# A change to a kernel

A Trainium2 kernel in Tile for eight cores. Each change is traced through the code before it is run; then its result is given, and at the end why.

## The inputs

From the reference program:

~~~python
kernel_name = 'mk_pixart_seq_d2_seqx_r2_33bc91'
~~~

The reference program's inputs, by name, type and shape, before any split over the cores:

~~~text
x: bfloat16 [8, 512, 512]
ctx_1024: bfloat16 [8, 77, 512]
cond_1024: bfloat16 [8, 512]
L0_xcond_Wq: bfloat16 [512, 512]
L0_xcond_bq: bfloat16 [512]
L0_xcond_Wkv: bfloat16 [512, 1024]
L0_xcond_bkv: bfloat16 [1024]
L0_xcond_Wp: bfloat16 [512, 512]
L0_xcond_bp: bfloat16 [512]
L0_xcond_Wss_q: bfloat16 [512, 1024]
L0_xcond_bss_q: bfloat16 [1024]
L0_xcond_Wss_kv: bfloat16 [512, 1024]
L0_xcond_bss_kv: bfloat16 [1024]
L1_xcond_W_mod: bfloat16 [512, 3072]
L1_xcond_b_mod: bfloat16 [3072]
L1_xcond_W_qkv: bfloat16 [512, 1536]
L1_xcond_b_qkv: bfloat16 [1536]
L1_xcond_W_proj: bfloat16 [512, 512]
L1_xcond_b_proj: bfloat16 [512]
L1_xcond_W_qc: bfloat16 [512, 512]
L1_xcond_b_qc: bfloat16 [512]
L1_xcond_W_kvc: bfloat16 [512, 1024]
L1_xcond_b_kvc: bfloat16 [1024]
L1_xcond_W_cproj: bfloat16 [512, 512]
L1_xcond_b_cproj: bfloat16 [512]
L1_xcond_W_mlp1: bfloat16 [512, 2048]
L1_xcond_b_mlp1: bfloat16 [2048]
L1_xcond_W_mlp2: bfloat16 [2048, 512]
L1_xcond_b_mlp2: bfloat16 [512]
~~~

## The kernel

This version passes the check below.

~~~python
from concourse import mybir
import concourse.bass as bass
from concourse.masks import make_identity
from concourse.kernels.custom_comms.mesh import tile_mesh_alltoall_device, tile_mesh_allgather_device
F32 = mybir.dt.float32
BF = mybir.dt.bfloat16
AF = mybir.ActivationFunctionType
ALU = mybir.AluOpType
ALL = ("core_a", "core_b", "hbm")
GROUPS = [list(range(8))]
SCALE = 32 ** -0.5
def input_shard_spec():
    return {
        "x": (ALL, None, None),
        "ctx_1024": (ALL, None, None),
        "L0_xcond_Wss_q": (None, ALL),
        "L0_xcond_Wss_kv": (None, ALL),
        "L1_xcond_W_mod": (None, ALL),
    }
def run(*gens):
    for g in gens:
        for _ in g:
            pass
def interleave(a, na, b, nb):
    ia = ib = 0
    la = lb = True
    while la or lb:
        if la and (not lb or ia * nb <= ib * na):
            ia += 1
            la = next(a, StopIteration) is not StopIteration
        else:
            ib += 1
            lb = next(b, StopIteration) is not StopIteration
def take(gen, n):
    for _ in range(n):
        if next(gen, StopIteration) is StopIteration:
            return
        yield
def kernel(tc, ins, outs):
    with (
        tc.tile_pool(name="wt", bufs=1) as wt,
        tc.tile_pool(name="act", bufs=1) as act,
        tc.tile_pool(name="small", bufs=3) as sm,
        tc.tile_pool(name="pS", bufs=2, space=bass.MemoryType.PSUM) as pS,
        tc.tile_pool(name="pA", bufs=2, space=bass.MemoryType.PSUM) as pA,
    ):
        build(tc, tc.nc, ins, outs, wt, act, sm, pS, pA)
def build(tc, nc, ins, outs, wt, act, sm, pS, pA):
    V, S, G, T = nc.vector, nc.scalar, nc.gpsimd, nc.tensor
    def psA(shape=(128, 512), dt=F32, th="a"):
        return pA.tile(list(shape), dt, name="ps" + th, tag=th)
    def after(ld, ev):
        tc.add_manual_dep(ld.ins, ev.ins.name,
                          mybir.DependencyInfo(mybir.DependencyClass.Sync, mybir.DependencyReason.DATA), reason="load order")
    def urgent(gen, offset):
        while True:
            with tc.high_priority(offset=offset):
                if next(gen, StopIteration) is StopIteration:
                    return
            yield
    phase = tc.block(schedule_with_timeline_sim=True)
    phase.__enter__()
    W = {}
    def slot(name, shape):
        r, c = ins[name].shape
        n = 1
        for d in shape[1:]:
            n *= d
        t = wt.tile([128, r // 128 * c], BF, name="w_" + name)
        v = t[:, 0:n]
        if len(shape) == 3:
            v = v.rearrange("p (a b) -> p a b", b=shape[2])
        return v
    def loadw(name, q=nc.sync, gate=None):
        r, c = ins[name].shape
        t = slot(name, [128, r // 128, c])
        W[name] = t
        ld = q.dma_start(t, ins[name].rearrange("(k p) c -> p k c", p=128))
        if gate is not None:
            after(ld, gate)
        return t
    def order(later, earlier):
        tc.add_manual_dep(later.ins, earlier.ins.name,
                          mybir.DependencyInfo(mybir.DependencyClass.NoSync, mybir.DependencyReason.SCHED_ONLY),
                          reason="issue order")
    warm = act.tile([128, 1], F32, name="warm")
    V.memset(warm[:], 0.0)
    S.activation(warm[:], warm[:], AF.Exp)
    cond = act.tile([8, 512], BF, name="cond")
    nc.sync.dma_start(cond[:], ins["cond_1024"][:, :])
    wmod = loadw("L1_xcond_W_mod")
    wssq = loadw("L0_xcond_Wss_q")
    wsskv = loadw("L0_xcond_Wss_kv")
    ctx = act.tile([77, 512], BF, name="ctx")
    nc.sync.dma_start(ctx[:], ins["ctx_1024"][0])
    brows = [act.tile([24, 128], BF, name="brow0"), act.tile([68, 128], BF, name="brow1")]
    boff = {}
    def loadb(names, i, q, gate=None):
        o = 0
        for n in names:
            c = ins[n].shape[0] // 128
            ld = q.dma_start(brows[i][o:o + c, :], ins[n][:].rearrange("(c p) -> c p", p=128))
            if gate is not None:
                order(ld, gate)
            boff[n] = (i, o)
            o += c
    xin = [act.tile([128, 2, 512], BF, name="xin%d" % i) for i in range(2)]
    for i in range(2):
        nc.sync.dma_start(xin[i][:], ins["x"][0, 256 * i:256 * i + 256].rearrange("(t p) c -> p t c", p=128))
    ident = act.tile([128, 128], BF, name="ident")
    make_identity(nc, ident[:])
    mhalf = act.tile([128, 2], F32, name="mhalf")
    G.memset(mhalf[:], -0.5)
    ones = act.tile([128, 128], BF, name="ones")
    G.memset(ones[:], 1.0)
    loadb(["L0_xcond_bss_q", "L0_xcond_bss_kv", "L0_xcond_bq", "L1_xcond_b_qc"], 0, nc.gpsimd)
    cps = psA((128, 32), BF)
    for j in range(4):
        T.transpose(cps[:, j * 8:(j + 1) * 8], cond[:, j * 128:(j + 1) * 128], ident[0:8, 0:8])
    ce = act.tile([128, 32], F32, name="ce")
    ce_exp = S.activation(ce[:], cps[:], AF.Exp, scale=-1.0)
    loadb(["L0_xcond_bkv", "L1_xcond_b_mod", "L1_xcond_b_qkv", "L1_xcond_b_kvc", "L1_xcond_b_mlp1"], 1, nc.scalar, ce_exp)
    V.tensor_scalar_add(ce[:], ce[:], 1.0)
    V.reciprocal(ce[:], ce[:])
    cs = act.tile([128, 32], BF, name="cs")
    silu = V.tensor_tensor(out=cs[:], in0=cps[:], in1=ce[:], op=ALU.mult)
    mps = psA((128, 5, 8))
    for i in range(5):
        for k in range(4):
            w = (wssq[:, k, :], wsskv[:, k, :], wmod[:, k, 0:128], wmod[:, k, 128:256], wmod[:, k, 256:384])[i]
            lastm = T.matmul(mps[:, i, :], w, cs[:, k * 8:(k + 1) * 8], start=(k == 0), stop=(k == 3))
    msend = act.tile([128, 8, 5], F32, name="msend")
    sent = V.tensor_copy(msend[:].rearrange("p s i -> p i s"), mps[:])
    mrecv = act.tile([128, 8, 5], F32, name="mrecv")
    tile_mesh_alltoall_device(tc, mrecv[:], msend[:], replica_groups=GROUPS)
    loadw("L0_xcond_Wkv", gate=sent)
    loadw("L0_xcond_Wq", gate=sent)
    bb = {}
    def loadbb(n):
        bb[n] = act.tile([128, 512], BF, name="bb_" + n)
        after(nc.sync.dma_start(bb[n][:], ins[n][:].partition_broadcast(128)), sent)
    loadbb("L0_xcond_bp")
    loadw("L0_xcond_Wp", gate=sent)
    loadw("L1_xcond_W_qkv", gate=sent)
    loadbb("L1_xcond_b_proj")
    loadw("L1_xcond_W_proj", gate=sent)
    loadw("L1_xcond_W_kvc", gate=sent)
    loadw("L1_xcond_W_qc", gate=sent)
    loadbb("L1_xcond_b_cproj")
    loadw("L1_xcond_W_cproj", gate=sent)
    loadw("L1_xcond_W_mlp1", gate=sent)
    loadbb("L1_xcond_b_mlp2")
    loadw("L1_xcond_W_mlp2", gate=sent)
    wps = psA((128, 512), F32, "b")
    for k in range(24):
        wm = T.matmul(wps[:, 0:256], ones[:], wmod[:, 1, 0:256], start=True, stop=True)
        if k == 0:
            order(wm, lastm)
    bcols = [None, None]
    def bias_columns(i):
        n = brows[i].shape[0]
        ps = psA((128, n), BF)
        T.transpose(ps[:], brows[i][:], ident[0:n, 0:n])
        bcols[i] = act.tile([128, n], F32, name="bcol%d" % i)
        V.tensor_copy(bcols[i][:], ps[:])
    def bc(n, j, w=1):
        i, o = boff[n]
        return bcols[i][:, o + j:o + j + w]
    def evac(out, ps, eng, sc=None, bi=None):
        if eng == "v":
            if sc is None and bi is None:
                V.tensor_copy(out, ps)
            elif sc is None:
                V.tensor_scalar_add(out, ps, bi)
            else:
                V.tensor_scalar(out=out, in0=ps, scalar1=sc, scalar2=bi, op0=ALU.mult, op1=ALU.add)
        else:
            if bi is None:
                S.copy(out, ps)
            elif sc is None:
                S.activation(out, ps, AF.Identity, bias=bi)
            else:
                S.activation(out, ps, AF.Identity, bias=bi, scale=sc)
    def ln(xts, P, eps, outs_, late=None):
        n = len(xts)
        mv = sm.tile([128, n, 2], F32, name="mv%d" % n)
        for t in range(n):
            st = sm.tile([128, 6], F32, name="st")
            bn = V.bn_stats(st[:P], xts[t])
            if late is not None:
                order(bn, late)
            V.bn_aggr(mv[:P, t, :], st[:P])
        rs = sm.tile([128, n], F32, name="rs%d" % n)
        V.tensor_scalar_add(rs[:P], mv[:P, :, 1], eps)
        G.tensor_tensor(out=rs[:P], in0=rs[:P], in1=mhalf[:P, 0:n], op=ALU.pow)
        for t in range(n):
            V.tensor_scalar(out=outs_[t], in0=xts[t], scalar1=mv[:P, t, 0:1], scalar2=rs[:P, t:t + 1],
                            op0=ALU.subtract, op1=ALU.mult)
    def transposed(h, nt, P, name, engs, th, sc=None, bi=None, bufs=1):
        o = act.tile([128, 4, nt * P], BF, name=name, bufs=bufs)
        for j in range(4):
            ps = psA((128, nt * P), BF, th)
            for t in range(nt):
                T.transpose(ps[:, t * P:(t + 1) * P], h[:P, t, j * 128:(j + 1) * 128], ident[:P, :P])
            evac(o[:, j, :], ps[:], engs[j % len(engs)], sc and sc(j), bi and bi(j))
        return o
    def proj_T(w, c0, src, n, bias, out, engs, th, js=range(4)):
        for j in js:
            ps = psA((128, n), F32, th)
            for k in range(4):
                T.matmul(ps[:], w[:, k, c0 + j * 128:c0 + (j + 1) * 128], src[:, k, :], start=(k == 0), stop=(k == 3))
            evac(out[:, j, :], ps[:], engs[j % len(engs)], None, bias(j))
            yield
    def value_tile(name, kts):
        o = act.tile([128, kts, 16, 33], BF, name=name)
        G.memset(o[:, :, :, 32:33], 1.0)
        return o
    def values(w, c0, src, t, P, o, kt, eng, th):
        ps = psA((128, 512), F32, th)
        for k in range(4):
            T.matmul(ps[:P], src[:, k, t * P:(t + 1) * P], w[:, k, c0:c0 + 512], start=(k == 0), stop=(k == 3))
        evac(o[:P, kt, :, 0:32], ps[:P].rearrange("p (h d) -> p h d", d=32), eng)
    def half_tile(name, bufs=2):
        return act.tile([128, 4, 256], BF, name=name, bufs=bufs)
    inv = act.tile([128, 6, 4, 8], F32, name="inv")
    class Attention:
        def __init__(self, n, qT, kT, va, kts, P, vbias, engs, th, safe):
            self.n, self.qT, self.kT, self.va, self.kts, self.P = n, qT, kT, va, kts, P
            self.vbias, self.engs, self.th, self.safe = vbias, engs, th, safe
            self.pt = {}
            self.aT = half_tile("aT", 3)
            self.after = None
        def pt_tile(self, g, pr, k0, w):
            self.pt[g, pr, k0] = act.tile([128, 2, w, 256], BF, name="PT%d" % w, bufs=14 if w == 2 else 6)
            return self.pt[g, pr, k0]
        def weights(self, g, pr, k0):
            P, w = self.P, min(self.kts, 2)
            PT = self.pt_tile(g, pr, k0, w)
            s = pS.tile([128, 2, 2, 256], F32, name="s")
            for kk in range(w):
                for i in range(2):
                    h = pr * 2 + i
                    self.score = T.matmul(s[:P, i, kk, :], self.kT[32 * h:32 * h + 32, g, (k0 + kk) * P:(k0 + kk + 1) * P],
                             self.qT[32 * h:32 * h + 32, g, :], start=True, stop=True)
            self.last = S.activation(PT[:P], s[:P, :, 0:w, :], AF.Exp, scale=SCALE)
            if self.after is not None:
                order(self.last, self.after)
                self.after = None
        def weights_safe(self, g, pr):
            P, w, n = self.P, min(self.kts, 2), self.P * self.kts
            PTs = [self.pt_tile(g, pr, k0, w) for k0 in range(0, self.kts, 2)]
            for i in range(2):
                h = pr * 2 + i
                for qi in range(2):
                    s = pS.tile([128, 512], F32, name="s")
                    T.matmul(s[:, 0:n], self.qT[32 * h:32 * h + 32, g, qi * 128:(qi + 1) * 128],
                             self.kT[32 * h:32 * h + 32, g, 0:n], start=True, stop=True)
                    m = sm.tile([128, 1], F32, name="m")
                    V.reduce_max(m[:], s[:, 0:n], axis=mybir.AxisListType.X)
                    V.tensor_scalar_mul(m[:], m[:], -SCALE)
                    pq = act.tile([128, 512], BF, name="yo1", bufs=2)
                    S.activation(pq[:, 0:n], s[:, 0:n], AF.Exp, scale=SCALE, bias=m[:])
                    for kt in range(self.kts):
                        ps = psA((128, 128), BF, self.th)
                        T.transpose(ps[:P], pq[:, kt * P:(kt + 1) * P], ident[:])
                        V.tensor_copy(PTs[kt // 2][:P, i, kt % 2, qi * 128:(qi + 1) * 128], ps[:P])
        def weigh(self, g, pr):
            P = self.P
            if pr == 0:
                self.av = psA((128, 2, 4, 33), F32, self.th)
            av = self.av
            for i in range(2):
                for qi in range(2):
                    for kt in range(self.kts):
                        mm = T.matmul(av[:, qi, 2 * pr + i, :], self.pt[g, pr, kt // 2 * 2][:P, i, kt % 2, qi * 128:(qi + 1) * 128],
                                 self.va[:P, kt, 4 * g + 2 * pr + i, :], start=(kt == 0), stop=(kt == self.kts - 1))
                        if i + qi + kt == 0 and not self.safe:
                            order(mm, self.score)
            if pr == 1:
                r = inv[:, self.n, g, :].rearrange("p (q h) -> p q h", q=2)
                V.reciprocal(r, av[:, :, :, 32])
                ob = sm.tile([128, 2, 128], BF, name="ob")
                V.tensor_tensor(out=ob[:].rearrange("p q (h d) -> p q h d", d=32), in0=av[:, :, :, 0:32],
                                in1=r.unsqueeze(3).to_broadcast([128, 2, 4, 32]), op=ALU.mult)
                ps = psA((128, 256), BF, self.th)
                for qi in range(2):
                    T.transpose(ps[:, qi * 128:(qi + 1) * 128], ob[:, qi, :], ident[:])
                evac(self.aT[:, g, :], ps[:], self.engs[g % len(self.engs)], None, self.vbias(g))
        def early(self, k0):
            for g in range(4):
                for pr in range(2):
                    self.weights(g, pr, k0)
                    yield
        def rest(self, k0s):
            prev = None
            for g in range(4):
                for pr in range(2):
                    if self.safe:
                        self.weights_safe(g, pr)
                    else:
                        for k0 in k0s:
                            self.weights(g, pr, k0)
                    yield
                    if prev is not None:
                        self.weigh(*prev)
                        yield
                    prev = (g, pr)
            self.weigh(*prev)
            yield
    marks = {}
    def post(aT, w, bias, xin_, x, hx, th, acts, eps=1e-6):
        for t in range(2):
            ps = psA((128, 512), F32, th)
            T.matmul(ps[:], ident[:], bias[:], start=True, stop=False)
            for k in range(4):
                T.matmul(ps[:], aT[:, k, t * 128:(t + 1) * 128], w[:, k, :], start=False, stop=(k == 3))
            rs = sm.tile([128, 1], F32, name="rs", bufs=6)
            if acts:
                ssum = sm.tile([128, 1], F32, name="sum")
                nm = sm.tile([128, 1], F32, name="nm", bufs=6)
                ssq = sm.tile([128, 1], F32, name="ssq")
                V.scalar_tensor_tensor(out=x[:, t, :], in0=ps[:], scalar=1.0, in1=xin_[:, t, :], op0=ALU.mult, op1=ALU.add,
                                       accum_out=ssum[:])
                V.tensor_scalar_mul(nm[:], ssum[:], -1.0 / 512)
                junk = act.tile([128, 512], BF, name="junk")
                S.activation(junk[:], x[:, t, :], AF.Square, bias=nm[:], accum_out=ssq[:])
                V.tensor_scalar(out=rs[:], in0=ssq[:], scalar1=1.0 / 512, scalar2=eps, op0=ALU.mult, op1=ALU.add)
            else:
                V.tensor_tensor(out=x[:, t, :], in0=ps[:], in1=xin_[:, t, :], op=ALU.add)
                mv = sm.tile([128, 2], F32, name="mv", bufs=6)
                st = sm.tile([128, 6], F32, name="st")
                V.bn_stats(st[:], x[:, t, :])
                V.bn_aggr(mv[:], st[:])
                V.tensor_scalar_add(rs[:], mv[:, 1:2], eps)
                nm = sm.tile([128, 1], F32, name="nm", bufs=6)
                V.tensor_scalar_mul(nm[:], mv[:, 0:1], -1.0)
            marks["pow"] = G.tensor_tensor(out=rs[:], in0=rs[:], in1=mhalf[:, 0:1], op=ALU.pow)
            marks["norm%d" % t] = (V, G)[t].tensor_scalar(out=hx[:, t, :], in0=x[:, t, :], scalar1=nm[:], scalar2=rs[:],
                                                          op0=ALU.add, op1=ALU.mult)
            yield
    mod_kv = act.tile([128, 8], F32, name="mod_kv")
    mod_q = act.tile([128, 8], F32, name="mod_q")
    mod_m = act.tile([128, 24], F32, name="mod_m")
    def modulations():
        bias_columns(0)
        V.tensor_tensor(out=mod_kv[:], in0=mrecv[:, :, 1], in1=bc("L0_xcond_bss_kv", 0, 8), op=ALU.add)
        V.tensor_scalar_add(mod_kv[:, 0:4], mod_kv[:, 0:4], 1.0)
        V.tensor_tensor(out=mod_q[:], in0=mrecv[:, :, 0], in1=bc("L0_xcond_bss_q", 0, 8), op=ALU.add)
        V.tensor_scalar_add(mod_q[:, 0:4], mod_q[:, 0:4], 1.0)
    def modulations_m():
        V.tensor_tensor(out=mod_m[:].rearrange("p (r i) -> p r i", i=3), in0=mrecv[:, :, 2:5],
                        in1=bc("L1_xcond_b_mod", 0, 24).rearrange("p (r i) -> p r i", i=3), op=ALU.add)
        V.tensor_scalar_add(mod_m[:, 4:8], mod_m[:, 4:8], 1.0)
        V.tensor_scalar_add(mod_m[:, 16:20], mod_m[:, 16:20], 1.0)
    gates = {}
    def gate_bcast(c0, name, th):
        ps = psA((128, 512), F32, th)
        for j in range(4):
            dg = sm.tile([128, 128], BF, name="dg")
            V.tensor_scalar_mul(dg[:], ident[:], mod_m[:, c0 + j:c0 + j + 1])
            T.matmul(ps[:, j * 128:(j + 1) * 128], ones[:], dg[:], start=True, stop=True)
        gates[name] = act.tile([128, 512], BF, name=name)
        V.tensor_copy(gates[name][:], ps[:])
    def fold_a():
        for k in range(4):
            f = G.tensor_tensor(out=W["L1_xcond_W_proj"][:, k, :], in0=W["L1_xcond_W_proj"][:, k, :], in1=gates["gate_a"][:], op=ALU.mult)
            order(f, marks["pow"])
    def fold_m(th):
        gate_bcast(20, "gate_m", th)
        yield
    def verdict():
        x = inv[:].rearrange("p a g h -> p (a g h)")
        ext = sm.tile([128, 2], F32, name="ext")
        order(V.reduce_max(ext[:, 0:1], x, axis=mybir.AxisListType.X), marks["norm0"])
        V.tensor_reduce(out=ext[:, 1:2], in_=x, op=ALU.min, axis=mybir.AxisListType.X)
        V.tensor_scalar(out=ext[:, 0:1], in0=ext[:, 0:1], scalar1=1e28, scalar2=None, op0=ALU.is_le)
        V.tensor_scalar(out=ext[:, 1:2], in0=ext[:, 1:2], scalar1=1e-34, scalar2=None, op0=ALU.is_ge)
        bad = sm.tile([128, 1], F32, name="bad")
        V.tensor_tensor(out=bad[:], in0=ext[:, 0:1], in1=ext[:, 1:2], op=ALU.mult)
        V.tensor_scalar(out=bad[:], in0=bad[:], scalar1=-1.0, scalar2=1.0, op0=ALU.mult, op1=ALU.add)
        return bad
    def decide(flags):
        s = sm.tile([128, 1], BF, name="fsum")
        order(V.reduce_max(s[:], flags, axis=mybir.AxisListType.X), marks["v"])
        ps = psA((128, 1), F32, "a")
        T.matmul(ps[:], ones[:], s[:], start=True, stop=True)
        fl = act.tile([128, 1], mybir.dt.int32, name="flag")
        V.tensor_scalar(out=fl[:], in0=ps[:], scalar1=0.5, scalar2=None, op0=ALU.is_ge)
        return nc.values_load(fl[0:1, 0:1], min_val=0, max_val=1)
    def forward(safe):
        h1 = act.tile([128, 1, 512], BF, name="h1")
        ln([ctx[:]], 77, 1e-5, [h1[:77, 0, :]], late=None if safe else sent)
        hxs = []
        for i in range(2):
            hx = act.tile([128, 2, 512], BF, name="hx", bufs=3)
            ln([xin[i][:, t, :] for t in range(2)], 128, 1e-5, [hx[:, t, :] for t in range(2)],
               late=None if safe else sent)
            hxs.append(hx)
        if not safe:
            modulations()
        c1T = transposed(h1, 1, 77, "c1T", "vs", "a", lambda j: mod_kv[:, j:j + 1], lambda j: mod_kv[:, 4 + j:5 + j])
        kT0 = act.tile([128, 4, 77], BF, name="kT0")
        va0 = value_tile("va0", 1)
        q0 = [half_tile("qT") for _ in range(2)]
        wkv, wq, wp, wqkv = W["L0_xcond_Wkv"], W["L0_xcond_Wq"], W["L0_xcond_Wp"], W["L1_xcond_W_qkv"]
        wproj, wkvc, wqc, wcproj = (W["L1_xcond_W_" + n] for n in ("proj", "kvc", "qc", "cproj"))
        wm1, wm2 = W["L1_xcond_W_mlp1"], W["L1_xcond_W_mlp2"]
        def queries0(i, th):
            xqT = transposed(hxs[i], 2, 128, "xT", "vs", th, lambda j: mod_q[:, j:j + 1], lambda j: mod_q[:, 4 + j:5 + j], bufs=2)
            yield
            yield from proj_T(wq, 0, xqT, 256, lambda j: bc("L0_xcond_bq", j), q0[i], "vs", th)
        if not safe:
            bias_columns(1)
        run(proj_T(wkv, 0, c1T, 77, lambda j: bc("L0_xcond_bkv", j), kT0, "vs", "a"))
        run(queries0(0, "b"))
        values(wkv, 512, c1T, 0, 77, va0, 0, "s", "a")
        x = [act.tile([128, 2, 512], F32, name="x", bufs=2) for _ in range(2)]
        if not safe:
            modulations_m()
        kT1 = act.tile([128, 4, 512], BF, name="kT1")
        va1 = value_tile("va1", 4)
        q1 = [half_tile("qT1") for _ in range(2)]
        def cross0(i, th):
            return Attention(i, q0[i], kT0, va0, 1, 77, lambda j: bc("L0_xcond_bkv", 4 + j), "v", th, safe)
        def qkv(i, aT, th):
            hx = act.tile([128, 2, 512], BF, name="hx", bufs=3)
            yield from urgent(post(aT, wp, bb["L0_xcond_bp"], xin[i], x[i], hx, th, acts=True), 400 if i else 0)
            xT = transposed(hx, 2, 128, "xT", "vs", th, lambda j: mod_m[:, 4 + j:5 + j], lambda j: mod_m[:, j:j + 1], bufs=2)
            yield
            for j in range(4):
                yield from proj_T(wqkv, 512, xT, 256, lambda j: bc("L1_xcond_b_qkv", 4 + j), kT1[:, :, 256 * i:256 * i + 256], "v", th, [j])
                yield from proj_T(wqkv, 0, xT, 256, lambda j: bc("L1_xcond_b_qkv", j), q1[i], "v", th, [j])
            for t in range(2):
                values(wqkv, 1024, xT, t, 128, va1, 2 * i + t, "v", th)
                yield
        att0 = [cross0(0, "a"), cross0(1, "a")]
        interleave(att0[0].rest([0]), 16, queries0(1, "b"), 5)
        if not safe:
            gate_bcast(8, "gate_a", "b")
            G.tensor_tensor(out=bb["L1_xcond_b_proj"][:], in0=bb["L1_xcond_b_proj"][:], in1=gates["gate_a"][:], op=ALU.mult)
        interleave(att0[1].rest([0]), 16, qkv(0, att0[0].aT, "b"), 15)
        att1 = [Attention(2 + i, q1[i], kT1, va1, 4, 128, lambda j: bc("L1_xcond_b_qkv", 8 + j), "v", "a", safe) for i in range(2)]
        kT2 = act.tile([128, 4, 77], BF, name="kT2")
        va2 = value_tile("va2", 1)
        def context2(th):
            h2 = act.tile([128, 1, 512], BF, name="h1")
            ln([ctx[:]], 77, 1e-6, [h2[:77, 0, :]])
            yield
            c2T = transposed(h2, 1, 77, "c1T", "v", th)
            yield
            yield from proj_T(wkvc, 0, c2T, 77, lambda j: bc("L1_xcond_b_kvc", j), kT2, "v", th)
            values(wkvc, 512, c2T, 0, 77, va2, 0, "v", th)
            yield
            if not safe:
                yield from fold_m(th)
        if safe:
            run(qkv(1, att0[1].aT, "a"), context2("b"), att1[0].rest([]), att1[1].rest([]))
        else:
            def early_context():
                yield from att1[0].early(0)
                yield from context2("b")
            interleave(early_context(), 14, qkv(1, att0[1].aT, "a"), 15)
            fold_a()
            run(att1[0].rest([2]))
        last = [None, None]
        gelus = [None, None]
        hx3 = [None, None]
        def after_self(i, th):
            hx = act.tile([128, 2, 512], BF, name="hx", bufs=3)
            yield from post(att1[i].aT, wproj, bb["L1_xcond_b_proj"], x[i], x[i], hx, th, acts=i == 1)
            xT = transposed(hx, 2, 128, "xT", "vs" if i else "v", th, bufs=2)
            yield
            q2 = half_tile("qT")
            yield from proj_T(wqc, 0, xT, 256, lambda j: bc("L1_xcond_b_qc", j), q2, "v", th)
            a2 = Attention(4 + i, q2, kT2, va2, 1, 77, lambda j: bc("L1_xcond_b_kvc", 4 + j), "v", th, safe)
            if i == 1 and not safe:
                while gelus[0] is None:
                    yield
                a2.after = gelus[0]
            yield from a2.rest([0])
            last[i] = None if safe else a2.last
            hx3[i] = act.tile([128, 2, 512], BF, name="hx", bufs=3)
            yield from post(a2.aT, wcproj, bb["L1_xcond_b_cproj"], x[i], x[i], hx3[i], th, acts=True)
        def mlp(i, th):
            xT = transposed(hx3[i], 2, 128, "xTm", "vs", th, lambda j: mod_m[:, 16 + j:17 + j], lambda j: mod_m[:, 12 + j:13 + j], bufs=2)
            yield
            flag = None
            for t in range(2):
                hT = slot(("L0_xcond_Wkv", "L0_xcond_Wq", "L0_xcond_Wp", "L1_xcond_W_qc")[2 * i + t], [128, 16, 128])
                for m in range(16):
                    ps = psA((128, 128), F32, "ab"[m % 2] if i else th)
                    for k in range(4):
                        T.matmul(ps[:], wm1[:, k, m * 128:(m + 1) * 128], xT[:, k, t * 128:(t + 1) * 128], start=(k == 0), stop=(k == 3))
                    g = S.activation(hT[:, m, :], ps[:], AF.Gelu_apprx_tanh, bias=bc("L1_xcond_b_mlp1", m))
                    if m == 0 and t == 0 and not safe:
                        order(g, att1[1].last if i == 0 else last[1])
                    yield
                if t == 1:
                    gelus[i] = g
                r0 = i * 256 + t * 128
                ncol = 2 if i == 1 and t == 1 else 1
                w = 512 // ncol
                for c in range(ncol):
                    cc = slice(c * w, c * w + w)
                    ex = 2 if i == 1 and t == 0 else 0
                    ps = psA((128, w), F32, th)
                    T.matmul(ps[:], ident[:], bb["L1_xcond_b_mlp2"][:, cc], start=True, stop=False)
                    for m in range(16):
                        T.matmul(ps[:], hT[:, m, :], wm2[:, m, cc], start=False, stop=(m == 15))
                        if m % 4 == 3:
                            yield
                    yo = act.tile([128, w + ex], BF, name="yo%d" % (ncol + ex), bufs=2 - ex // 2)
                    yg = act.tile([128, 512], F32, name="yg", bufs=2)
                    V.tensor_tensor(out=yg[:, 0:w], in0=ps[:], in1=gates["gate_m"][:, cc], op=ALU.mult)
                    marks["v"] = V.tensor_tensor(out=yo[:, 0:w], in0=yg[:, 0:w], in1=x[i][:, t, cc], op=ALU.add)
                    if ex:
                        if safe:
                            V.memset(yo[:, w:w + ex], 0.0)
                        else:
                            V.tensor_copy(yo[:, w:w + ex], verdict()[:].to_broadcast([128, 2]))
                    if ncol == 2 and c == 0:
                        every = slot("L1_xcond_W_kvc", [128, 8, w])
                    elif t == 0:
                        every = slot("L1_xcond_W_qkv", [128, 8, w + ex])
                    else:
                        every = act.tile([128, 8, w], BF, name="every%d" % ncol)[:]
                    tile_mesh_allgather_device(tc, every, yo[:], "R p f -> S p R f", replica_groups=GROUPS)
                    nc.sync.dma_start(outs[0][:, r0:r0 + 128, cc].rearrange("b p f -> p b f"), every[:, :, 0:w])
                    if ex and not safe:
                        flag = act.tile([128, 8], BF, name="flags")
                        G.tensor_copy(flag[:], every[:, :, w])
                    yield
            return flag
        if safe:
            for i in range(2):
                run(after_self(i, "a"), mlp(i, "b"))
            return None
        r, f = att1[1].rest([0, 2]), urgent(after_self(0, "b"), 300)
        interleave(take(r, 10), 10, take(f, 7), 7)
        interleave(take(r, 1), 1, take(f, 16), 16)
        interleave(r, 5, f, 3)
        interleave(urgent(after_self(1, "a"), 500), 30, mlp(0, "b"), 45)
        flag = []
        def second():
            flag.append((yield from mlp(1, "b")))
        run(second())
        return decide(flag[0][:])
    flag = forward(False)
    phase.__exit__(None, None, None)
    with tc.If(flag > 0):
        for n in ("L0_xcond_Wkv", "L0_xcond_Wq", "L0_xcond_Wp", "L1_xcond_W_qkv", "L1_xcond_W_kvc", "L1_xcond_W_qc"):
            loadw(n)
        forward(True)
~~~

## The check

Each version is built for the chip and then run in the instruction-level simulator with its race detector on. The run must end, and the outputs must be finite and agree with the reference within bounds. A version can fail by a data race, a semaphore race, a deadlock, NaN or inf, wrong values, a read of memory that it has not written, or a refusal by the build. The simulator fills memory that was never written with NaN and refuses most reads of bytes that still belong to an earlier tile. Tile gives a tile its slot at its first write; tiles of one tag take their slots in the order in which the code first writes them, while other ready work may be reordered; a deadlock over slots is found when the kernel is built. The race detector takes semaphore waits and drains, with what follows from them, as order. Queue order serves between TensorE's matmuls and transposes, except in the row-tile case below; on another engine it does not order a compute instruction's write after an earlier compute instruction's read, whatever the distance. It also counts as data races, when nothing orders them, two engines on one PSUM bank and 32-partition quadrant, reads included; two matmuls from different row tiles of one tiling mode into one bank and quadrant; and two Pool instructions in which different Q7 cores both read or both write the same 16 partitions, the cores being counted from each operand's start partition. A wait on an engine's compute instruction covers its earlier compute instructions. Most reads of SBUF or PSUM bytes last written under another tensor's name are refused, padding included.

## Change 1, to the kernel above

~~~diff
--- before.py
+++ after.py
@@ -31,6 +31,9 @@
         else:
             ib += 1
             lb = next(b, StopIteration) is not StopIteration
+def seq(*gens):
+    for g in gens:
+        yield from g
 def take(gen, n):
     for _ in range(n):
         if next(gen, StopIteration) is StopIteration:
@@ -197,7 +200,7 @@
             V.tensor_scalar(out=outs_[t], in0=xts[t], scalar1=mv[:P, t, 0:1], scalar2=rs[:P, t:t + 1],
                             op0=ALU.subtract, op1=ALU.mult)
     def transposed(h, nt, P, name, engs, th, sc=None, bi=None, bufs=1):
-        o = act.tile([128, 4, nt * P], BF, name=name, bufs=bufs)
+        o = act.tile([128, 4, nt * P], BF, name="%s%d" % (name, nt), bufs=bufs)
         for j in range(4):
             ps = psA((128, nt * P), BF, th)
             for t in range(nt):
@@ -224,34 +227,37 @@
         return act.tile([128, 4, 256], BF, name=name, bufs=bufs)
     inv = act.tile([128, 6, 4, 8], F32, name="inv")
     class Attention:
-        def __init__(self, n, qT, kT, va, kts, P, vbias, engs, th, safe):
-            self.n, self.qT, self.kT, self.va, self.kts, self.P = n, qT, kT, va, kts, P
+        def __init__(self, r, qT, kT, va, kts, P, n, vbias, engs, th, safe):
+            self.r, self.qT, self.kT, self.va, self.kts, self.P, self.n = r, qT, kT, va, kts, P, n
             self.vbias, self.engs, self.th, self.safe = vbias, engs, th, safe
+            self.w, self.nq = min(kts, 512 // n), n // 128
             self.pt = {}
-            self.aT = half_tile("aT", 3)
+            self.aT = act.tile([128, 4, n], BF, name="aT%d" % self.nq, bufs=3)
             self.after = None
-        def pt_tile(self, g, pr, k0, w):
-            self.pt[g, pr, k0] = act.tile([128, 2, w, 256], BF, name="PT%d" % w, bufs=14 if w == 2 else 6)
+        def pt_tile(self, g, pr, k0):
+            big = self.w * self.n == 512
+            self.pt[g, pr, k0] = act.tile([128, 2, self.w, self.n], BF, name="PT%d" % (self.w * self.n),
+                                          bufs=11 if big else 6 if self.n == 256 else 4, tag="PT%d" % (self.w * self.n))
             return self.pt[g, pr, k0]
         def weights(self, g, pr, k0):
-            P, w = self.P, min(self.kts, 2)
-            PT = self.pt_tile(g, pr, k0, w)
-            s = pS.tile([128, 2, 2, 256], F32, name="s")
+            P, w, n = self.P, self.w, self.n
+            PT = self.pt_tile(g, pr, k0)
+            s = pS.tile([128, 2, 512], F32, name="s")
             for kk in range(w):
                 for i in range(2):
                     h = pr * 2 + i
-                    self.score = T.matmul(s[:P, i, kk, :], self.kT[32 * h:32 * h + 32, g, (k0 + kk) * P:(k0 + kk + 1) * P],
-                             self.qT[32 * h:32 * h + 32, g, :], start=True, stop=True)
-            self.last = S.activation(PT[:P], s[:P, :, 0:w, :], AF.Exp, scale=SCALE)
+                    self.score = T.matmul(s[:P, i, kk * n:(kk + 1) * n], self.kT[32 * h:32 * h + 32, g, (k0 + kk) * P:(k0 + kk + 1) * P],
+                                          self.qT[32 * h:32 * h + 32, g, :], start=True, stop=True)
+            self.last = S.activation(PT[:P].rearrange("p i w n -> p i (w n)"), s[:P, :, 0:w * n], AF.Exp, scale=SCALE)
             if self.after is not None:
                 order(self.last, self.after)
                 self.after = None
         def weights_safe(self, g, pr):
-            P, w, n = self.P, min(self.kts, 2), self.P * self.kts
-            PTs = [self.pt_tile(g, pr, k0, w) for k0 in range(0, self.kts, 2)]
+            P, w, n = self.P, self.w, self.P * self.kts
+            PTs = [self.pt_tile(g, pr, k0) for k0 in range(0, self.kts, w)]
             for i in range(2):
                 h = pr * 2 + i
-                for qi in range(2):
+                for qi in range(self.nq):
                     s = pS.tile([128, 512], F32, name="s")
                     T.matmul(s[:, 0:n], self.qT[32 * h:32 * h + 32, g, qi * 128:(qi + 1) * 128],
                              self.kT[32 * h:32 * h + 32, g, 0:n], start=True, stop=True)
@@ -263,27 +269,27 @@
                     for kt in range(self.kts):
                         ps = psA((128, 128), BF, self.th)
                         T.transpose(ps[:P], pq[:, kt * P:(kt + 1) * P], ident[:])
-                        V.tensor_copy(PTs[kt // 2][:P, i, kt % 2, qi * 128:(qi + 1) * 128], ps[:P])
+                        V.tensor_copy(PTs[kt // w][:P, i, kt % w, qi * 128:(qi + 1) * 128], ps[:P])
         def weigh(self, g, pr):
-            P = self.P
+            P, w, nq = self.P, self.w, self.nq
             if pr == 0:
-                self.av = psA((128, 2, 4, 33), F32, self.th)
+                self.av = psA((128, nq, 4, 33), F32, self.th)
             av = self.av
             for i in range(2):
-                for qi in range(2):
+                for qi in range(nq):
                     for kt in range(self.kts):
-                        mm = T.matmul(av[:, qi, 2 * pr + i, :], self.pt[g, pr, kt // 2 * 2][:P, i, kt % 2, qi * 128:(qi + 1) * 128],
-                                 self.va[:P, kt, 4 * g + 2 * pr + i, :], start=(kt == 0), stop=(kt == self.kts - 1))
+                        mm = T.matmul(av[:, qi, 2 * pr + i, :], self.pt[g, pr, kt // w * w][:P, i, kt % w, qi * 128:(qi + 1) * 128],
+                                      self.va[:P, kt, 4 * g + 2 * pr + i, :], start=(kt == 0), stop=(kt == self.kts - 1))
                         if i + qi + kt == 0 and not self.safe:
                             order(mm, self.score)
             if pr == 1:
-                r = inv[:, self.n, g, :].rearrange("p (q h) -> p q h", q=2)
+                r = inv[:, self.r // 2, g, 4 * (self.r % 2):4 * (self.r % 2) + 4 * nq].rearrange("p (q h) -> p q h", q=nq)
                 V.reciprocal(r, av[:, :, :, 32])
-                ob = sm.tile([128, 2, 128], BF, name="ob")
+                ob = sm.tile([128, nq, 128], BF, name="ob%d" % nq)
                 V.tensor_tensor(out=ob[:].rearrange("p q (h d) -> p q h d", d=32), in0=av[:, :, :, 0:32],
-                                in1=r.unsqueeze(3).to_broadcast([128, 2, 4, 32]), op=ALU.mult)
-                ps = psA((128, 256), BF, self.th)
-                for qi in range(2):
+                                in1=r.unsqueeze(3).to_broadcast([128, nq, 4, 32]), op=ALU.mult)
+                ps = psA((128, self.n), BF, self.th)
+                for qi in range(nq):
                     T.transpose(ps[:, qi * 128:(qi + 1) * 128], ob[:, qi, :], ident[:])
                 evac(self.aT[:, g, :], ps[:], self.engs[g % len(self.engs)], None, self.vbias(g))
         def early(self, k0):
@@ -308,8 +314,8 @@
             self.weigh(*prev)
             yield
     marks = {}
-    def post(aT, w, bias, xin_, x, hx, th, acts, eps=1e-6):
-        for t in range(2):
+    def post(nt, aT, w, bias, xin_, x, hx, th, acts, eps=1e-6):
+        for t in range(nt):
             ps = psA((128, 512), F32, th)
             T.matmul(ps[:], ident[:], bias[:], start=True, stop=False)
             for k in range(4):
@@ -392,7 +398,7 @@
         ln([ctx[:]], 77, 1e-5, [h1[:77, 0, :]], late=None if safe else sent)
         hxs = []
         for i in range(2):
-            hx = act.tile([128, 2, 512], BF, name="hx", bufs=3)
+            hx = act.tile([128, 2, 512], BF, name="hx2", bufs=3)
             ln([xin[i][:, t, :] for t in range(2)], 128, 1e-5, [hx[:, t, :] for t in range(2)],
                late=None if safe else sent)
             hxs.append(hx)
@@ -421,10 +427,10 @@
         va1 = value_tile("va1", 4)
         q1 = [half_tile("qT1") for _ in range(2)]
         def cross0(i, th):
-            return Attention(i, q0[i], kT0, va0, 1, 77, lambda j: bc("L0_xcond_bkv", 4 + j), "v", th, safe)
+            return Attention(2 * i, q0[i], kT0, va0, 1, 77, 256, lambda j: bc("L0_xcond_bkv", 4 + j), "v", th, safe)
         def qkv(i, aT, th):
-            hx = act.tile([128, 2, 512], BF, name="hx", bufs=3)
-            yield from urgent(post(aT, wp, bb["L0_xcond_bp"], xin[i], x[i], hx, th, acts=True), 400 if i else 0)
+            hx = act.tile([128, 2, 512], BF, name="hx2", bufs=3)
+            yield from urgent(post(2, aT, wp, bb["L0_xcond_bp"], xin[i], x[i], hx, th, acts=True), 400 if i else 0)
             xT = transposed(hx, 2, 128, "xT", "vs", th, lambda j: mod_m[:, 4 + j:5 + j], lambda j: mod_m[:, j:j + 1], bufs=2)
             yield
             for j in range(4):
@@ -439,7 +445,9 @@
             gate_bcast(8, "gate_a", "b")
             G.tensor_tensor(out=bb["L1_xcond_b_proj"][:], in0=bb["L1_xcond_b_proj"][:], in1=gates["gate_a"][:], op=ALU.mult)
         interleave(att0[1].rest([0]), 16, qkv(0, att0[0].aT, "b"), 15)
-        att1 = [Attention(2 + i, q1[i], kT1, va1, 4, 128, lambda j: bc("L1_xcond_b_qkv", 8 + j), "v", "a", safe) for i in range(2)]
+        qs1 = (q1[0], q1[1][:, :, 0:128], q1[1][:, :, 128:256])
+        att1 = [Attention((4, 6, 7)[i], qs1[i], kT1, va1, 4, 128, (256, 128, 128)[i], lambda j: bc("L1_xcond_b_qkv", 8 + j), "v", "a", safe)
+                for i in range(3)]
         kT2 = act.tile([128, 4, 77], BF, name="kT2")
         va2 = value_tile("va2", 1)
         def context2(th):
@@ -454,7 +462,7 @@
             if not safe:
                 yield from fold_m(th)
         if safe:
-            run(qkv(1, att0[1].aT, "a"), context2("b"), att1[0].rest([]), att1[1].rest([]))
+            run(qkv(1, att0[1].aT, "a"), context2("b"), *(a.rest([]) for a in att1))
         else:
             def early_context():
                 yield from att1[0].early(0)
@@ -462,66 +470,75 @@
             interleave(early_context(), 14, qkv(1, att0[1].aT, "a"), 15)
             fold_a()
             run(att1[0].rest([2]))
-        last = [None, None]
-        gelus = [None, None]
-        hx3 = [None, None]
+        last = [None] * 3
+        gelus = [None] * 3
+        hx3 = [None] * 3
+        xs = (x[0], x[1][:, 0:1, :], x[1][:, 1:2, :])
         def after_self(i, th):
-            hx = act.tile([128, 2, 512], BF, name="hx", bufs=3)
-            yield from post(att1[i].aT, wproj, bb["L1_xcond_b_proj"], x[i], x[i], hx, th, acts=i == 1)
-            xT = transposed(hx, 2, 128, "xT", "vs" if i else "v", th, bufs=2)
-            yield
-            q2 = half_tile("qT")
-            yield from proj_T(wqc, 0, xT, 256, lambda j: bc("L1_xcond_b_qc", j), q2, "v", th)
-            a2 = Attention(4 + i, q2, kT2, va2, 1, 77, lambda j: bc("L1_xcond_b_kvc", 4 + j), "v", th, safe)
-            if i == 1 and not safe:
-                while gelus[0] is None:
-                    yield
+            nt = 1 if i else 2
+            n = 128 * nt
+            hx = act.tile([128, nt, 512], BF, name="hx%d" % nt, bufs=3)
+            yield from post(nt, att1[i].aT, wproj, bb["L1_xcond_b_proj"], xs[i], xs[i], hx, th, acts=i > 0)
+            xT = transposed(hx, nt, 128, "xT", "vs" if i else "v", th, bufs=2)
+            yield
+            q2 = act.tile([128, 4, n], BF, name="q2%d" % nt, bufs=2)
+            yield from proj_T(wqc, 0, xT, n, lambda j: bc("L1_xcond_b_qc", j), q2, "v", th)
+            a2 = Attention((8, 10, 11)[i], q2, kT2, va2, 1, 77, n, lambda j: bc("L1_xcond_b_kvc", 4 + j), "v", th, safe)
+            if i == 2 and not safe:
+                assert gelus[0] is not None
                 a2.after = gelus[0]
             yield from a2.rest([0])
             last[i] = None if safe else a2.last
-            hx3[i] = act.tile([128, 2, 512], BF, name="hx", bufs=3)
-            yield from post(a2.aT, wcproj, bb["L1_xcond_b_cproj"], x[i], x[i], hx3[i], th, acts=True)
+            hx3[i] = act.tile([128, nt, 512], BF, name="hx%d" % nt, bufs=3)
+            yield from post(nt, a2.aT, wcproj, bb["L1_xcond_b_cproj"], xs[i], xs[i], hx3[i], th, acts=True)
         def mlp(i, th):
-            xT = transposed(hx3[i], 2, 128, "xTm", "vs", th, lambda j: mod_m[:, 16 + j:17 + j], lambda j: mod_m[:, 12 + j:13 + j], bufs=2)
+            nt = 1 if i else 2
+            n = 128 * nt
+            xT = transposed(hx3[i], nt, 128, "xTm", "vs", th, lambda j: mod_m[:, 16 + j:17 + j], lambda j: mod_m[:, 12 + j:13 + j], bufs=nt % 2 + 1)
             yield
             flag = None
-            for t in range(2):
-                hT = slot(("L0_xcond_Wkv", "L0_xcond_Wq", "L0_xcond_Wp", "L1_xcond_W_qc")[2 * i + t], [128, 16, 128])
-                for m in range(16):
-                    ps = psA((128, 128), F32, "ab"[m % 2] if i else th)
-                    for k in range(4):
-                        T.matmul(ps[:], wm1[:, k, m * 128:(m + 1) * 128], xT[:, k, t * 128:(t + 1) * 128], start=(k == 0), stop=(k == 3))
-                    g = S.activation(hT[:, m, :], ps[:], AF.Gelu_apprx_tanh, bias=bc("L1_xcond_b_mlp1", m))
-                    if m == 0 and t == 0 and not safe:
-                        order(g, att1[1].last if i == 0 else last[1])
-                    yield
-                if t == 1:
-                    gelus[i] = g
-                r0 = i * 256 + t * 128
-                ncol = 2 if i == 1 and t == 1 else 1
+            hT = slot(("L0_xcond_Wkv", "L0_xcond_Wq", "L0_xcond_Wp")[i], [128, 16, n])
+            for m in range(16):
+                if i:
+                    ps = psA((128, n), F32, "ab"[m % 2])[:]
+                else:
+                    if m % 4 == 0:
+                        s4 = pS.tile([128, 2, 512], F32, name="s")
+                    ps = s4[:, m % 4 // 2, m % 2 * 256:m % 2 * 256 + 256]
+                for k in range(4):
+                    T.matmul(ps, wm1[:, k, m * 128:(m + 1) * 128], xT[:, k, :], start=(k == 0), stop=(k == 3))
+                g = S.activation(hT[:, m, :], ps, AF.Gelu_apprx_tanh, bias=bc("L1_xcond_b_mlp1", m))
+                if m == 0 and not safe:
+                    for e in ((att1[2].last, last[1]), (last[2],), (last[2],))[i]:
+                        order(g, e)
+                gelus[i] = g if m == 15 else None
+                yield
+            for t in range(nt):
+                r0 = (0, 256, 384)[i] + t * 128
+                ncol = 2 if i == 2 else 1
                 w = 512 // ncol
                 for c in range(ncol):
                     cc = slice(c * w, c * w + w)
-                    ex = 2 if i == 1 and t == 0 else 0
+                    ex = 2 if i == 2 and c == 0 else 0
                     ps = psA((128, w), F32, th)
                     T.matmul(ps[:], ident[:], bb["L1_xcond_b_mlp2"][:, cc], start=True, stop=False)
                     for m in range(16):
-                        T.matmul(ps[:], hT[:, m, :], wm2[:, m, cc], start=False, stop=(m == 15))
+                        T.matmul(ps[:], hT[:, m, t * 128:(t + 1) * 128], wm2[:, m, cc], start=False, stop=(m == 15))
                         if m % 4 == 3:
                             yield
-                    yo = act.tile([128, w + ex], BF, name="yo%d" % (ncol + ex), bufs=2 - ex // 2)
-                    yg = act.tile([128, 512], F32, name="yg", bufs=2)
+                    yo = act.tile([128, w + ex], BF, name="yo%d" % (ncol + ex), bufs=2 - c - ex // 2)
+                    yg = act.tile([128, 512], F32, name="yg", bufs=1)
                     V.tensor_tensor(out=yg[:, 0:w], in0=ps[:], in1=gates["gate_m"][:, cc], op=ALU.mult)
-                    marks["v"] = V.tensor_tensor(out=yo[:, 0:w], in0=yg[:, 0:w], in1=x[i][:, t, cc], op=ALU.add)
+                    marks["v"] = V.tensor_tensor(out=yo[:, 0:w], in0=yg[:, 0:w], in1=xs[i][:, t, cc], op=ALU.add)
                     if ex:
                         if safe:
                             V.memset(yo[:, w:w + ex], 0.0)
                         else:
                             V.tensor_copy(yo[:, w:w + ex], verdict()[:].to_broadcast([128, 2]))
-                    if ncol == 2 and c == 0:
-                        every = slot("L1_xcond_W_kvc", [128, 8, w])
-                    elif t == 0:
-                        every = slot("L1_xcond_W_qkv", [128, 8, w + ex])
+                    if ex or (i == 0 and t == 1):
+                        every = slot("L1_xcond_W_kvc", [128, 8, w + ex])
+                    elif t == 0 and i < 2:
+                        every = slot("L1_xcond_W_qkv", [128, 8, w])
                     else:
                         every = act.tile([128, 8, w], BF, name="every%d" % ncol)[:]
                     tile_mesh_allgather_device(tc, every, yo[:], "R p f -> S p R f", replica_groups=GROUPS)
@@ -532,22 +549,28 @@
                     yield
             return flag
         if safe:
-            for i in range(2):
+            for i in range(3):
                 run(after_self(i, "a"), mlp(i, "b"))
             return None
-        r, f = att1[1].rest([0, 2]), urgent(after_self(0, "b"), 300)
-        interleave(take(r, 10), 10, take(f, 7), 7)
-        interleave(take(r, 1), 1, take(f, 16), 16)
-        interleave(r, 5, f, 3)
-        interleave(urgent(after_self(1, "a"), 500), 30, mlp(0, "b"), 45)
+        r0, f0 = att1[1].rest([0]), urgent(after_self(0, "b"), 300)
+        interleave(take(r0, 12), 12, take(f0, 7), 7)
+        interleave(take(r0, 2), 2, take(f0, 16), 16)
+        r1, f1 = att1[2].rest([0]), after_self(1, "b")
+        interleave(seq(r0, take(r1, 12)), 14, seq(take(f1, 1), f0, take(f1, 5)), 8)
+        interleave(take(r1, 2), 2, take(f1, 16), 16)
+        run(r1)
+        m0, f2 = mlp(0, "b"), urgent(after_self(2, "a"), 500)
+        interleave(seq(f1, take(f2, 5)), 6, take(m0, 17), 17)
+        interleave(f2, 18, m0, 10)
+        run(mlp(1, "b"))
         flag = []
-        def second():
-            flag.append((yield from mlp(1, "b")))
-        run(second())
+        def final():
+            flag.append((yield from mlp(2, "b")))
+        run(final())
         return decide(flag[0][:])
     flag = forward(False)
     phase.__exit__(None, None, None)
     with tc.If(flag > 0):
-        for n in ("L0_xcond_Wkv", "L0_xcond_Wq", "L0_xcond_Wp", "L1_xcond_W_qkv", "L1_xcond_W_kvc", "L1_xcond_W_qc"):
+        for n in ("L0_xcond_Wkv", "L0_xcond_Wq", "L0_xcond_Wp", "L1_xcond_W_qkv", "L1_xcond_W_kvc"):
             loadw(n)
         forward(True)
~~~

### Trace

1. Hunks in diff order.
 - `seq` chains generators.
 - `transposed` now names its tags by `nt`: `xT2`, `xT1`, `xTm2`, `xTm1`, `c1T1`.
 - `Attention` takes the row width `n` and a result index `r`. Its tags are `aT2`/`aT1` (3 bufs each) and `PT512` (11), `PT256` (6), `PT128` (4). The `s` tile becomes [128,2,512].
 - `weigh`, `ob%d` and `inv` are indexed by `nq`.
 - `post` takes `nt`.
 - The second 256-row half of the self-attention and later stages is cut into two 128-row blocks: `qs1`, `xs`, three `att1`.
 - `mlp` does one hT per block, in the slots of Wkv, Wq and Wp. Block 0 uses `pS` tiles for its gelu inputs.
 - `every` slots, `yo`, `yg` and the position of the flag columns move.
 - The schedule of generators is rewritten.
 - `W_qc` is no longer reloaded in the safe branch.

2. PSUM. Is the new `s` legal? [128,2,512] fp32 is two banks as before; 2 bufs give 4 banks, plus 4 from `pA`, so 8. With n=128 and kts=4, w = min(4, 4) = 4, and `s[:P, i, kk*n:(kk+1)*n]` covers columns 0 to 511 of bank i. Bank i receives only row tile h = 2pr+i, so no two row tiles meet in one bank within a tile. With n=256, w=2 gives the old layout.
 For `mlp(0)`, m=0 and m=1 share bank 0 at columns 0 and 256. Each group runs k=0..3 to its end before the next begins. The Trainium skill on PSUM says `first_mm` clears bits and not data, so a finished group keeps its values. The ACT read against the next PE write is an overlap on one bank in one tile, which Tile serialises.

3. PT slots: can 11 deadlock? `early(0)` fills 8. `rest([2])` adds weights(0,0,2) and weights(0,1,2), a peak of 10, and then weigh(0,0) frees two. The twelfth allocation can take slot 0, which weigh(0,0) has freed; at the sixteenth, (3,1), slot 4 is free too, which belonged to (2,0) and was weighed just before. `att1[1]` and `att1[2]` need one tile per pair and keep two live. Enough.

4. `inv`: r = 0, 2, 4, 8 fill all 8 columns of rows 0, 1, 2, 4. r = 6, 7 fill row 3 in halves 0:4 and 4:8, and r = 10, 11 fill row 5 likewise. `verdict` in `mlp(2)` finds all six rows written.

5. Weight slots. Wkv is 4·1024 = 4096 elements per partition, and hT for block 0 is 16·256 = 4096. Wq and Wp hold 2048 = 16·128. `every` in W_kvc needs 8·512 = 4096 or 8·258 = 2064, of 4096. W_qkv has 4·1536 = 6144, and 4096 are needed. W_qc is clobbered no more, so dropping its reload is consistent. Space shrinks with PT512 (−6 KiB), `every1` (−8) and `yg` (−2), and grows by aT1 (+3), hx1 (+3), `q2` tags (+6), xT1 (+2) and PT128 (+2): about level.

6. The new schedule, counted. `rest` yields once per weights and once per weigh: weights of pair p ends at yield 2p for p≥1, weigh of pair p−1 at 2p+1, and the final weigh of pair 7 at yield 16. So `att1[1].rest([0])` has 16 yields.
 - `take(r0, 12)` and `take(r0, 2)` consume exactly 14, since `take` makes n calls to `next` and stops. Yield 14 is the weights of pair 7, (3,1). Still to run are weigh(3,0) at yield 15 and weigh(3,1) at yield 16.
 - f0 has 2+1+4+16+2 = 25 yields, 23 of them taken; its last two `post` steps remain.

7. Next comes `interleave(seq(r0, take(r1, 12)), 14, seq(take(f1, 1), f0, take(f1, 5)), 8)`. Does f1 start after `att1[1]` is finished? By hand:
 - ia=0, ib=0: `0*8 <= 0*14` holds, so a advances: weigh(3,0). ia=1.
 - `1*8 <= 0*14` is false, so b advances: `take(f1, 1)` makes the first `next` of `after_self(1, "b")`.
 - That runs `post(1, att1[1].aT, ...)` with t=0 up to its yield. It emits `for k in range(4): T.matmul(ps[:], aT[:, k, t * 128:(t + 1) * 128], w[:, k, :], ...)`, and so reads `aT[:, 3, 0:128]`.
 - ib=1: `1*8 <= 1*14` holds, so a advances: weigh(3,1). Only here, with pr == 1 and g = 3, does `evac(self.aT[:, g, :], ps[:], ...)` write `aT[:, 3, :]`.
 So the code reads the last quarter of `aT` one step before the code writes it.

8. Can anything else have written those bytes? The tag `aT1` has 3 bufs; `att1[1].aT` is the first tile of that tag to be written, and weigh(0,1), (1,1), (2,1) wrote only `[:, 0..2, :]`. No earlier `aT1` tile exists, and the old name `aT` is gone. Could the scheduler move the write ahead of the read? Dependencies follow code order: the read comes first, so the later `evac` is a write after a read and waits for the matmul. The read therefore always precedes the write, on every schedule. That ordering also keeps it from being a data race.

9. The other starts, for comparison. f0 starts after `run(att1[0].rest([2]))`, complete. f2 starts after `run(r1)`, complete. f1 has 1+1+4+16+1 = 23 yields, 22 taken before `seq(f1, take(f2, 5))`. Its next step sets `last[1]` first, before `m0` reaches its gelu with m=0. `take(m0, 17)` covers the transposes and 16 gelus, so `gelus[0]` is set before f2 passes its assertion (f2 reaches it after its sixth yield). These hold, and only the first step of f1 is early.

10. Forecast. The build has no space or shape obstacle that the printed lines show, and slots suffice. The certain fault is the matmul with k=3 in `post` for block 1, reading `att1[1].aT[:, 3, :]` before any write. Those bytes are NaN-filled memory that was never written; were the read let through, NaN would spread into x and the outputs. The read is met first, so an uninitialised read is forecast, with NaN as the nearest alternative label.

Verdict before the run: it reads memory that it has not written, or goes out of bounds (chance of passing: 4 in 100).

### Result

The version read memory that it had not written, or went out of bounds.

~~~text
concourse.bass_interp.WorkerFailure: Worker process crashed during simulation: 1 (exit code 1), 2 (exit code 1), 3 (exit code 1), 4 (exit code 1), 5 (exit code 1), 6 (exit code 1), 7 (exit code 1), 8 (exit code 1)
Worker 1 raised RuntimeError: Attempt to read data for sbuf tensor aT1_772 (id: 114) accessed memory that's uninitialized
(The other workers' errors are in this exception's `raised`, and on stderr.)
~~~

## Trying a fix

Step 7 found it: the uninitialized tensor `aT1_772` is `att1[1].aT`, read by `post` in f1's first step before weigh(3,1) writes its last quarter. The repair must start f1 after `r0` writes that quarter; draining `f0` first does so. Step 9's other starts hold.

~~~diff
--- before.py
+++ after.py
@@ -557,5 +557,5 @@
         interleave(take(r0, 2), 2, take(f0, 16), 16)
         r1, f1 = att1[2].rest([0]), after_self(1, "b")
-        interleave(seq(r0, take(r1, 12)), 14, seq(take(f1, 1), f0, take(f1, 5)), 8)
+        interleave(seq(r0, take(r1, 12)), 14, seq(f0, take(f1, 6)), 8)
         interleave(take(r1, 2), 2, take(f1, 16), 16)
         run(r1)
~~~

The order is now weigh(3,0), an f0 step, weigh(3,1), the last f0 step, two steps of `r1`, then f1's first step, which finds `aT` whole. f1 still gives six steps there, so the later counts and the assertion on `gelus[0]` stay as traced. No tile or slot size changes; `b` tiles of f0 and f1 now come one after the other. The main risk is a later fault that the early crash hid. Chance of passing: 85 in 100.

The patched version passed the check.

The run confirms that the new stepping order passes the whole check; no chip ran the patched version. The patch cures the fault and leaves the 128-row blocks and the total of eight steps alone. It gives up starting f1 before f0's last `post` steps. One f0 step ahead of `take(f1, 1)` would be another place to mend, since by the same count weigh(3,1) would then come before f1's first step; no run tried it.

## Why change 1 failed

Deciding rule: dependencies follow the order in which the code writes instructions, so a write that the code emits later waits behind the read and cannot fill the bytes first. The check refuses most reads of bytes that were never written, among them this matmul's read of the last quarter of `aT` at f1's first step. In the first kernel `interleave(r, 5, f, 3)` finished `r` before `after_self(1, "a")` began.

The fault would matter on a chip too: the code makes that matmul multiply whatever the quarter of `aT` held, giving wrong rows (not run).

The trace in hindsight. The forecast was right. Step 7 decided it, by counting yields into `interleave`; step 8 closed the escape that another writer or a reordering could fill the bytes. In step 3 "weighed just before" is loose: weigh(2,0) comes before weights(3,0), and the step just before weights(3,1) is weigh(2,1); slot 4 is free either way. The 16 yields of `rest`, 25 of `f0` and 23 of `f1` hold, as do the rows of `inv` and the SBUF sums in step 5. The failing run settles that the build accepts the version and that the early read is met. The patched version settles the other doubts, PSUM sharing in `mlp(0)`, slot counts and space, since it keeps those lines and passes. No second fault showed.

To carry over. When a change interleaves generators, count the steps of producer and consumer, and check that each part of a buffer is written by a step that comes before the step that first reads that part.
